# Layer-normed cross-attention, then a gated feed-forward block with quantized weights and activations

A Trainium2 kernel in raw Bass, and a series of changes to it. Each change is traced through the code, then its result is given.

`build_attention` runs a software pipeline over slots `l` and `qt`. In it TensorE works on scores, value products and a list of side jobs in two PSUM banks `J`, while ScalarE, VectorE and GpSimd split results into high and low parts. Batches 0 to 2 run in a `Fori` loop and the last one is unrolled; `xacc` collects the output projection on top of `x` and is stored to `x1` at the end of each batch. `build_ffn` then runs 73 TensorE jobs through six PSUM banks: weight transposes (`WT`), activation transposes (`YT`), gate and up products (`GU`) and down products (`DN`). ScalarE and VectorE empty those banks, quantize and multiply. Within each of the two parts, every order between engines and DMAs comes from counting semaphores such as `full`, `res_done`, `gs_done`, `job_done` and `xacc_in`.

## The inputs

The reference program's inputs, by name, type and shape:

~~~text
x: float32 [4, 512, 256]
ctx_1024: float32 [4, 1024, 256]
L0_xattn_gamma_x: float32 [256]
L0_xattn_beta_x: float32 [256]
L0_xattn_gamma_l: float32 [256]
L0_xattn_beta_l: float32 [256]
L0_xattn_Wq: float32 [256, 512]
L0_xattn_Wkv: float32 [256, 1024]
L0_xattn_Wo: float32 [512, 256]
L0_ffn_w_gate: float32 [768, 256]
L0_ffn_w_up: float32 [768, 256]
L0_ffn_w_down: float32 [256, 768]
~~~

## The kernel

This version passes the check below. Parts that the changes do not touch are left out, as marked.

~~~python
from contextlib import ExitStack
import concourse.bass as bass
from concourse import mybir
F32 = mybir.dt.float32
F32R = mybir.dt.float32r
ALU = mybir.AluOpType
ACT = mybir.ActivationFunctionType
AX = mybir.AxisListType
B, NQ, NC, D = 4, 512, 1024, 256
H, HD = 8, 64
INNER = H * HD
NK = NC + NQ
QT = NQ // 128
KT = NK // 128
PAIRS = H // 2
DK = D // 128
FF = 768
BLK = 32
EPS = 1e-5
SCALE = float(HD) ** -0.5
KC = KT // QT
def slot_jobs(l, last):
# ... lines 23 to 47 left out
FIRST_JOBS = [("LN", g, k) for g in range(3) for k in range(DK)] + [
    ("Q", 0, 0), ("K", 0, 0), ("K", 0, 2), ("K", 0, 1),
    ("V", 0, 0), ("VT", 0, 0), ("V", 0, 1), ("VT", 0, 1), ("V", 0, 2), ("VT", 0, 2)]
def count_jobs(ls, last):
    return sum(len(k) for l in ls for s in slot_jobs(l, last) for k in s)
JOBS_BEFORE = len(FIRST_JOBS) + count_jobs(range(0, 2), False)
JOBS_BATCH = count_jobs(range(2, 10), False)
assert JOBS_BEFORE % 2 == 0 and JOBS_BATCH % 2 == 0
def build_attention(nc, x, ctx_in, g_x, b_x, g_l, b_l, Wq, Wkv, Wo, cos, sin, eye, x1):
    with ExitStack() as st:
        def sb(name, shape, dt=F32):
            return st.enter_context(nc.sbuf_tensor(name, shape, dt))
        def ps(name, shape):
            return st.enter_context(nc.psum_tensor(name, shape, F32))
        def sem(name):
            return st.enter_context(nc.semaphore(name))
# ... lines 64 to 99 left out
        S = ps("S", [128, NK])
        PT = [ps(f"PT{i}", [128, NQ]) for i in range(2)]
        O = ps("O", [128, NQ])
        J = [ps(f"J{i}", [128, NQ]) for i in range(2)]
# ... lines 104 to 126 left out
        def wait(eng, s, value):
            if isinstance(value, int) and value <= 0:
                return
            eng.wait_ge(s, value)
        class Jobs:
            def __init__(self):
                self.at = 0
                self.turns_b = 0
            def take(self, b):
                c = self.at
                self.at += 1
                self.bank = (c % 2)
                self.n = c + JOBS_BATCH * b if not isinstance(b, int) else c
                self.turn = c // 2 + (JOBS_BATCH // 2) * b if not isinstance(b, int) else c // 2
                return self
        def program(eng, slot, first, batch_start=None, batch_end=None):
            jobs = Jobs()
            first(jobs)
            for l in range(0, 2):
                for qt in range(QT):
                    slot(0, l, qt, False, slot_jobs(l, False)[qt], jobs)
            assert jobs.at == JOBS_BEFORE
            with eng.Fori(0, B - 1) as b:
                if batch_start:
                    batch_start(b)
                for l in range(2, 10):
                    for qt in range(QT):
                        slot(b, l, qt, False, slot_jobs(l, False)[qt], jobs)
                if batch_end:
                    batch_end(b, jobs)
            jobs.at = JOBS_BEFORE + JOBS_BATCH * (B - 1)
            b = B - 1
            if batch_start:
                batch_start(b)
            for l in range(2, 10):
                for qt in range(QT):
                    slot(b, l, qt, True, slot_jobs(l, True)[qt], jobs)
            if batch_end:
                batch_end(b, jobs)
        def lin(b, per, const):
            return b * per + const
        def has_scores(l, last):
            return not (last and l >= H)
        def has_tiles(l, last):
            return l >= 1 and not (last and l > H)
        block = st.enter_context(nc.Block())
        @block.sync
        def _(sp):
            def load_tok(batch, grp):
                slot = grp % 2
                src = x[bass.ds(batch * QT, QT)] if grp == 0 else \
                    ctx_in[bass.ds(batch * (NC // 128) + (grp - 1) * QT, QT)]
                sp.dma_start(tok[slot][:, :, :], src.rearrange("t p d -> p t d")).then_inc(tok_in[slot], 16)
            def load_wqk(pn, p):
                wait(sp, wqk_done, pn)
                c = p % PAIRS * 128
                sp.dma_start(wraw[:, :, 0, :], Wq.rearrange("(k p) n -> p k n", p=128)[:, :, c:c + 128]).then_inc(wqk_in, 16)
                sp.dma_start(wraw[:, :, 1, :], Wkv.rearrange("(k p) n -> p k n", p=128)[:, :, c:c + 128]).then_inc(wqk_in, 16)
            def load_wv(pn, p):
                wait(sp, wv_done, pn)
                c = INNER + p % PAIRS * 128
                sp.dma_start(wraw[:, :, 2, :], Wkv.rearrange("(k p) n -> p k n", p=128)[:, :, c:c + 128]).then_inc(wv_in, 16)
            load_tok(0, 0)
            load_tok(0, 1)
            sp.dma_start(ident[:, :], eye).then_inc(const_in, 16)
            for i, (g, bt) in enumerate(((g_x, b_x), (g_l, b_l))):
                sp.dma_start(gb[:, i, 0, :], g.rearrange("(k p) -> p k", p=128), allow_slow_non_contiguous=True).then_inc(const_in, 16)
                sp.dma_start(gb[:, i, 1, :], bt.rearrange("(k p) -> p k", p=128), allow_slow_non_contiguous=True).then_inc(const_in, 16)
            load_wqk(0, 0)
            load_wv(0, 0)
            sp.dma_start(cos_s[:, :], cos).then_inc(const_in, 16)
            sp.dma_start(sin_s[:, :], sin).then_inc(const_in, 16)
            sp.dma_start(prob[0][:, 0, 0:PAIRS * D].rearrange("p (k n) -> p k n", k=PAIRS),
                         Wo.rearrange("(k p) n -> p k n", p=128)).then_inc(wo_in, 16)
            def job(b, l, last, k, j):
                kind, p, i = k
                if kind in "QK":
                    m = {("Q", 0): 0, ("K", 0): 1, ("K", 2): 2, ("K", 1): 3}[(kind, i)]
                    s = m % 2
                    if kind == "K" and i < 2:
                        wait(sp, k_step, lin(b, 4 * 2 * PAIRS, 4 * (2 * p + i + 1)))
                    else:
                        wait(sp, job_done[j.bank], j.turn + 1)
                    for h in range(2):
                        for t in range(2):
                            if kind == "Q":
                                sp.dma_start(qs[p % 2][64 * t:64 * t + 64, h, :, :].bitcast(F32),
                                             parts[s][64 * h:64 * h + 64, :, :].bitcast(F32)).then_inc(dealt[s], 16)
                            else:
                                sp.dma_start(keys[p % 2][64 * t:64 * t + 64, h, i * NQ:(i + 1) * NQ].bitcast(F32),
                                             parts[s][64 * h:64 * h + 64, t, :].bitcast(F32)).then_inc(dealt[s], 16)
                if kind == "LN" and p == 0 and i == DK - 1:
                    wait(sp, job_ready, j.n + 1)
                    nb = b + 1 if l is not None else 0
                    load_tok(nb, 2)
            def slot(b, l, qt, last, js, jobs):
                if qt == 0 and l % 2 == 1 and not (last and l // 2 + 2 >= PAIRS):
                    load_wqk(lin(b, PAIRS, l // 2 + 2), l // 2 + 2)
                if qt == 0 and l % 2 == 0 and not (last and l // 2 + 1 >= PAIRS):
                    load_wv(lin(b, PAIRS, l // 2 + 1), l // 2 + 1)
                for ks in js:
                    for k in ks:
                        job(b, l, last, k, jobs.take(b))
            def first(jobs):
                for k in FIRST_JOBS:
                    job(0, None, False, k, jobs.take(0))
                load_wqk(1, 1)
            def batch_start(b):
                wait(sp, x1_out, b * 16)
                sp.dma_start(xacc[:, :, :], x[bass.ds(b * QT, QT)].rearrange("t p d -> p t d")).then_inc(xacc_in, 16)
                if not isinstance(b, int):
                    wait(sp, s_ready, lin(b, 4 * H, 4 * 2 + 1))
                    load_tok(b + 1, 0)
                    load_tok(b + 1, 1)
            def batch_end(b, jobs):
                c = jobs.at - 1
                wait(sp, job_done[c % 2], (c // 2 + 1 + (JOBS_BATCH // 2) * b) if not isinstance(b, int) else c // 2 + 1)
                wait(sp, job_done[(c - 1) % 2], ((c - 1) // 2 + 1 + (JOBS_BATCH // 2) * b) if not isinstance(b, int) else (c - 1) // 2 + 1)
                sp.dma_start(x1[bass.ds(b * QT, QT)].rearrange("t p d -> p t d"), xacc[:, :, :]).then_inc(x1_out, 16)
            program(sp, slot, first, batch_start, batch_end)
            sp.wait_ge(x1_out, 16 * B)
        @block.tensor
        def _(pe):
            def three(out, lh, ll, rh, rl, n=DK):
                steps = [(a, c, k) for k in range(n) for a, c in ((lh, rh), (ll, rh), (lh, rl))]
                for i, (a, c, k) in enumerate(steps):
                    mm = pe.matmul(out, a(k), c(k), start=i == 0, stop=i == len(steps) - 1)
                return mm
            def job(b, l, k, j):
                kind, p, i = k
                wait(pe, job_done[j.bank], j.turn)
                out = J[j.bank]
                if kind == "LN":
                    nb = b + 1 if l is not None else 0
                    wait(pe, tok_done, nb * 3 + p + 1)
                    for t in range(QT):
                        mm = pe.transpose(out[:, t * 128:(t + 1) * 128], tok[p % 2][:, t, i * 128:(i + 1) * 128], ident[:, :])
                elif kind in "QKV":
                    pn = lin(b, PAIRS, p)
                    w = {"Q": 0, "K": 1, "V": 2}[kind]
                    wait(pe, wv_done if kind == "V" else wqk_done, pn + 1)
                    nb = b + p // PAIRS
                    grp = {"Q": 1, "K": (2, 3, 1)[i], "V": 3}[kind]
                    wait(pe, xn_done, nb * (3 * DK) + DK * grp)
                    c = NC if kind == "Q" else i * NQ
                    mm = three(out[:, :], lambda k: wh[:, k, w, :], lambda k: wl[:, k, w, :],
                               lambda k: xnh[:, k, c:c + NQ], lambda k: xnl[:, k, c:c + NQ])
                elif kind == "VT":
                    wait(pe, job_done[v_bank[0]], v_turn[0])
                    for t in range(4):
                        mm = pe.transpose(out[:, t * 128:(t + 1) * 128], vt[:, t * 128:(t + 1) * 128], ident[:, :])
                elif kind == "RB":
                    wait(pe, rb_done, lin(b, PAIRS, p + 1))
                    for t in range(QT):
                        mm = pe.transpose(out[:, t * 128:(t + 1) * 128], oc[:, t * 128:(t + 1) * 128], ident[:, :])
                elif kind == "WO":
                    wait(pe, ol_done, lin(b, PAIRS, p + 1))
                    for t in range(2):
                        qt = 2 * i + t
                        mm = three(out[:, t * D:(t + 1) * D], lambda k: oh[:, qt * 128:(qt + 1) * 128],
                                   lambda k: ol[:, qt * 128:(qt + 1) * 128],
                                   lambda k: woh[:, p % PAIRS, :], lambda k: wol[:, p % PAIRS, :], 1)
                if kind == "V":
                    v_bank[0], v_turn[0] = j.bank, j.turn + 1
                mm.then_inc(job_ready, 1)
            v_bank, v_turn = [0], [0]
            def values(g, c, kt, h, par):
                wait(pe, pl_done, c + 1)
                if kt == 0:
                    wait(pe, os_done, g)
                v = vals[par][:, kt, h, :, :].rearrange("p a d -> p (a d)")
                pe.matmul(O[:, :], v, pth[:, kt % 2, :], start=kt == 0, stop=False)
                pe.matmul(O[:, :], v, ptl[:, kt % 2, :], start=False, stop=kt == KT - 1).then_inc(pv_done, 1)
# ... lines 300 to 333 left out
            def first(jobs):
                wait(pe, const_in, 16 * 7)
                for k in FIRST_JOBS:
                    job(0, None, k, jobs.take(0))
            program(pe, slot, first)
        @block.scalar
        def _(act):
            def split_wqk(pn):
                wait(act, wqk_in, 32 * (pn + 1))
                nc.scalar.activation(wh[:, :, 0:2, :], wraw[:, :, 0:2, :], ACT.Copy).then_inc(wqk_hi, 1)
            def split_wv(pn):
                wait(act, wv_in, 16 * (pn + 1))
                nc.scalar.activation(wh[:, :, 2, :], wraw[:, :, 2, :], ACT.Copy).then_inc(wv_hi, 1)
            def job(b, l, k, j):
                kind, p, i = k
                src = J[j.bank]
                if kind == "LN":
                    nb = b + 1 if l is not None else 0
                    wait(act, job_ready, j.n + 1)
                    g = 1 if p == 0 else 0
                    col = NC if p == 0 else (p - 1) * NQ
                    nc.scalar.activation(xnh[:, i, col:col + NQ], src[:, :], ACT.Identity, scale=gb[:, g, 0, i:i + 1],
                                         bias=gb[:, g, 1, i:i + 1]).then_inc(xn_hi, 1)
                elif kind == "Q" or (kind == "K" and i == 2):
                    wait(act, job_ready, j.n + 1)
                    m = 0 if kind == "Q" else 2
                    wait(act, dealt[0], lin(b, 64 * 2 * PAIRS, 64 * (2 * p + m // 2)))
                    nc.scalar.activation(parts[0][:, 0, :], src[:, :], ACT.Copy,
                                         scale=SCALE if kind == "Q" else 1.0).then_inc(part_hi, 1)
                elif kind == "K":
                    wait(act, job_ready, j.n + 1)
                    wait(act, k_step, lin(b, 4 * 2 * PAIRS, 4 * (2 * p + i)))
                    for q in range(4):
                        o = q ^ 1
                        mm = nc.scalar.activation(rot[32 * q:32 * q + 32, :], src[32 * o:32 * o + 32, :], ACT.Copy)
                    mm.then_inc(rot_done, 1)
                elif kind == "V":
                    wait(act, job_ready, j.n + 1)
                    nc.scalar.activation(vt[:, :], src[:, :], ACT.Copy).then_inc(job_done[j.bank], 1)
                elif kind == "VT":
                    wait(act, job_ready, j.n + 1)
                    nc.scalar.activation(vals[p % 2][:, 4 * i:4 * i + 4, :, 0, :],
                                         src[:, :].rearrange("p (k h d) -> p k h d", k=4, h=2), ACT.Copy).then_inc(v_hi, 1)
                elif kind == "RB":
                    wait(act, job_done[j.bank], j.turn + 1)
                    nc.scalar.activation(oh[:, :], osum[:, :], ACT.Copy).then_inc(oh_done, 1)
            def leading(b, c, kt):
                wait(act, t_ready, c + 1)
                wait(act, pv_done, c - 1)
                nc.scalar.activation(pth[:, kt % 2, :], PT[kt % 2][:, :], ACT.Copy).then_inc(ph_done, 1)
            def slot(b, l, qt, last, js, jobs):
                for k in range(KC):
                    kt = KC * qt + k
                    if has_tiles(l, last):
                        leading(b, lin(b, KT * H, KT * (l - 1) + kt), kt)
                    if qt == 0 and k == 0 and l >= 2:
                        g = lin(b, H, l - 2)
                        h = l % 2
                        wait(act, pv_done, lin(b, KT * H, KT * (l - 1)))
                        wait(act, os_done, g)
                        nc.scalar.activation(oc[64 * h:64 * h + 64, :], O[64 - 64 * h:128 - 64 * h, :], ACT.Copy).then_inc(oc_done, 1)
                    for kk in js[k]:
                        job(b, l, kk, jobs.take(b))
                    if k == 1 and has_scores(l, last):
                        t = lin(b, 4 * H, 4 * l + qt)
                        wait(act, max_done, t + 1)
                        nc.scalar.activation(prob[l % 2][:, qt, :], S[:, :], ACT.Exp, bias=nmax[:, (4 * l + qt) % 8:(4 * l + qt) % 8 + 1],
                                             accum_out=sums[:, l // 2 % 2, qt, l % 2:l % 2 + 1]).then_inc(exp_done, 1)
                if qt == 1 and l % 2 == 1 and not (last and l // 2 + 2 >= PAIRS):
                    split_wqk(lin(b, PAIRS, l // 2 + 2))
                if qt == 1 and l % 2 == 0 and not (last and l // 2 + 1 >= PAIRS):
                    split_wv(lin(b, PAIRS, l // 2 + 1))
# ... lines 406 to 419 left out
        def _(dve):
            def stats(batch, grp):
                s = grp % 2
                n = batch * 3 + grp
# ... lines 424 to 434 left out
            def job(b, l, k, j):
                kind, p, i = k
                src = J[j.bank]
                done = job_done[j.bank]
                if kind == "LN":
                    nb = b + 1 if l is not None else 0
                    n = nb * (3 * DK) + DK * p + i
                    g = 1 if p == 0 else 0
                    wait(dve, xn_hi, n + 1)
                    wait(dve, xn_done, n)
                    dve.tensor_scalar(fb[:, :], src[:, :], gb[:, g, 0, i:i + 1], gb[:, g, 1, i:i + 1],
                                      ALU.mult, ALU.add).then_inc(done, 1)
                elif kind == "Q":
                    wait(dve, part_hi, lin(b, 2 * PAIRS, 2 * p + 1))
                    dve.scalar_tensor_tensor(parts[0][:, 1, :], src[:, :], SCALE, parts[0][:, 0, :].bitcast(F32),
                                             ALU.mult, ALU.subtract).then_inc(done, 1)
                elif kind == "K" and i == 2:
                    wait(dve, part_hi, lin(b, 2 * PAIRS, 2 * p + 2))
                    dve.tensor_tensor(parts[0][:, 1, :], src[:, :], parts[0][:, 0, :].bitcast(F32),
                                      ALU.subtract).then_inc(done, 1)
                elif kind == "K":
                    wait(dve, rot_done, lin(b, 2 * PAIRS, 2 * p + i + 1))
                    dve.tensor_tensor(kcos[:, :], src[:, :], cos_s[:, i * NQ:(i + 1) * NQ], ALU.mult).then_inc(done, 1)
                elif kind == "VT":
                    wait(dve, v_hi, lin(b, 3 * PAIRS, 3 * p + i + 1))
                    v = vals[p % 2]
                    dve.tensor_tensor(v[:, 4 * i:4 * i + 4, :, 1, :], src[:, :].rearrange("p (k h d) -> p k h d", k=4, h=2),
                                      v[:, 4 * i:4 * i + 4, :, 0, :].bitcast(F32), ALU.subtract).then_inc(done, 1)
                elif kind == "RB":
                    wait(dve, job_ready, j.n + 1)
                    dve.tensor_tensor(osum[:, :], src[:, :], osum[:, :], ALU.mult).then_inc(done, 1)
                elif kind == "WO":
                    wait(dve, job_ready, j.n + 1)
                    if p == 0:
                        wait(dve, xacc_in, lin(b, 16, 16))
                    dve.tensor_tensor(xacc[:, 2 * i:2 * i + 2, :], src[:, :].rearrange("p (t d) -> p t d", t=2),
                                      xacc[:, 2 * i:2 * i + 2, :], ALU.add).then_inc(done, 1)
            def slot(b, l, qt, last, js, jobs):
                if has_scores(l, last):
                    t = lin(b, 4 * H, 4 * l + qt)
                    c = (4 * l + qt) % 8
                    wait(dve, s_ready, t + 1)
                    dve.tensor_reduce(nmax[:, c:c + 1], S[:, :], AX.X, ALU.max, negate=True).then_inc(max_done, 1)
                for k in range(KC):
                    kt = KC * qt + k
                    if has_tiles(l, last):
                        c = lin(b, KT * H, KT * (l - 1) + kt)
                        wait(dve, ph_done, c + 1)
                        dve.tensor_tensor(ptl[:, kt % 2, :], PT[kt % 2][:, :], pth[:, kt % 2, :].bitcast(F32),
                                          ALU.subtract).then_inc(pl_done, 1)
                    if qt == 0 and k == 0 and l >= 2:
                        h = l % 2
                        wait(dve, oc_done, lin(b, H, l - 1))
                        dve.tensor_tensor(osum[64 * h:64 * h + 64, :], O[64 * h:64 * h + 64, :], oc[64 * h:64 * h + 64, :],
                                          ALU.add).then_inc(os_done, 1)
                        if h == 1:
                            p = (l - 3) // 2
# ... lines 492 to 512 left out
        def _(pool):
            STEPS = 11
            def carrier():
                pool.tensor_tensor(carry[:, 1:2], negh[:, 0:1], negh[:, 0:1], ALU.mult)
            def norm(batch, grp):
                s = grp % 2
                n0 = batch * STEPS + (0, 7, 9)[grp]
                var = mv[:, s, :, 1]
                ve, r1, w, w2, w3, r2 = (lnt[:, i, :] for i in range(6))
                wait(pool, mv_done, batch * 3 + grp + 1)
                wait(pool, tok_done, batch * 3 + grp)
                carrier()
                pool.tensor_scalar(ve, var, EPS, None, ALU.add).then_inc(ln_step, 1)
# ... lines 526 to 529 left out
                if grp == 0:
                    pool.tensor_tensor(w, r1, r1, ALU.mult).then_inc(ln_step, 1)
                    wait(pool, ln_step, n0 + 3)
                    pool.tensor_tensor(w2, w, var, ALU.mult).then_inc(ln_step, 1)
                    wait(pool, ln_step, n0 + 4)
                    carrier()
                    pool.tensor_scalar(w3, w2, EPS, None, ALU.add).then_inc(ln_step, 1)
                    wait(pool, ln_step, n0 + 5)
                    pool.tensor_tensor(r2, w3, negh[:, :], ALU.pow).then_inc(ln_step, 1)
                    wait(pool, ln_step, n0 + 6)
                    pool.tensor_tensor(w, r1, r2, ALU.mult).then_inc(ln_step, 1)
                    r = w
                wait(pool, ln_step, n0 + (7 if grp == 0 else 2))
# ... lines 543 to 547 left out
            def split_wqk(pn):
                wait(pool, wqk_hi, pn + 1)
                pool.tensor_tensor(wl[:, :, 0:2, :], wraw[:, :, 0:2, :], wh[:, :, 0:2, :].bitcast(F32), ALU.subtract).then_inc(wqk_done, 1)
            def split_wv(pn):
                wait(pool, wv_hi, pn + 1)
                pool.tensor_tensor(wl[:, :, 2, :], wraw[:, :, 2, :], wh[:, :, 2, :].bitcast(F32), ALU.subtract).then_inc(wv_done, 1)
            def job(b, l, k, j):
                kind, p, i = k
                if kind == "LN":
                    nb = b + 1 if l is not None else 0
                    col = NC if p == 0 else (p - 1) * NQ
                    wait(pool, job_done[j.bank], j.turn + 1)
                    pool.tensor_tensor(xnl[:, i, col:col + NQ], fb[:, :], xnh[:, i, col:col + NQ].bitcast(F32),
                                       ALU.subtract).then_inc(xn_done, 1)
                elif kind == "K" and i < 2:
                    n = lin(b, 4 * 2 * PAIRS, 4 * (2 * p + i))
                    wait(pool, rot_done, lin(b, 2 * PAIRS, 2 * p + i + 1))
                    pool.tensor_tensor(rot[:, :], rot[:, :], sin_s[:, i * NQ:(i + 1) * NQ], ALU.mult).then_inc(k_step, 1)
                    wait(pool, k_step, n + 1)
                    wait(pool, job_done[j.bank], j.turn + 1)
                    pool.tensor_tensor(kcos[:, :], kcos[:, :], rot[:, :], ALU.add).then_inc(k_step, 1)
                    wait(pool, k_step, n + 2)
                    wait(pool, dealt[1], lin(b, 64 * 2 * PAIRS, 64 * (2 * p + i)))
                    carrier()
                    pool.tensor_copy(parts[1][:, 0, :], kcos[:, :]).then_inc(k_step, 1)
                    wait(pool, k_step, n + 3)
                    pool.tensor_tensor(parts[1][:, 1, :], kcos[:, :], parts[1][:, 0, :].bitcast(F32), ALU.subtract).then_inc(k_step, 1)
                elif kind == "RB":
                    wait(pool, oh_done, lin(b, PAIRS, p + 1))
                    pool.tensor_tensor(ol[:, :], osum[:, :], oh[:, :].bitcast(F32), ALU.subtract).then_inc(ol_done, 1)
            def slot(b, l, qt, last, js, jobs):
                if qt == 0 and l >= 2 and l % 2 == 1:
                    wait(pool, os_done, lin(b, H, l - 1))
                    wait(pool, rinv_done, lin(b, PAIRS, (l - 1) // 2))
                    carrier()
                    pool.tensor_copy(oc[:, :].rearrange("p (a d) -> p a d", d=HD),
                                     rinv[:, :].unsqueeze(2).to_broadcast([128, 2 * QT, HD])).then_inc(rb_done, 1)
                for ks in js:
                    for k in ks:
# ... lines 587 to 598 left out
            def first(jobs):
# ... lines 600 to 606 left out
                pool.tensor_tensor(wol[:, :, :], prob[0][:, 0, 0:PAIRS * D].rearrange("p (k n) -> p k n", k=PAIRS),
                                   woh[:, :, :].bitcast(F32), ALU.subtract).then_inc(wo_done, 1)
                wait(pool, const_in, 16 * 7)
                for k in FIRST_JOBS:
# ... lines 611 to 615 left out
MAGIC = 1.5 * 2.0 ** 23
QMAX = 32767.0
NT = B * NQ // 128
TOK = B * NQ
OT = FF // 128
NW = 2 * OT * D + DK * FF
def build_ffn(nc, x1, Wg, Wu, Wd, eye, out):
    with ExitStack() as st:
        def sb(name, shape, dt=F32):
            return st.enter_context(nc.sbuf_tensor("f_" + name, shape, dt))
        def sem(name):
            return st.enter_context(nc.semaphore("f_" + name))
# ... lines 628 to 632 left out
        U = sb("U", [128, OT * TOK])
        G = sb("G", [128, OT * TOK])
# ... lines 635 to 643 left out
        rstd = sb("rstd", [128, NT])
        wsc = sb("wsc", [128, 2, NW // BLK])
        pmax = sb("pmax", [128, 4])
        part = sb("part", [128, 6, 24])
        one = sb("one", [1, 8])
        sc = sb("sc", [128, 8])
        rs = sb("rs", [128, 8])
        tmp = sb("tmp", [128, 8])
        magic = sb("magic", [128, 2])
        bank = [st.enter_context(nc.psum_tensor(f"f_bank{i}", [128, 512], F32)) for i in range(6)]
        mrow = st.enter_context(nc.psum_tensor("f_mrow", [128, 512], F32))
        mcol = st.enter_context(nc.psum_tensor("f_mcol", [128, 512], F32))
        w_in, id_in = sem("w_in"), sem("id_in")
        x_in = [sem(f"x_in{i}") for i in range(4)]
        chain = sem("chain")
        var_done, rstd_step, cst = sem("var_done"), sem("rstd_step"), sem("cst")
        w_done = sem("w_done")
        y_done = sem("y_done")
        job_ready = sem("job_ready")
        hi_done = sem("hi_done")
        full = [sem(f"full{i}") for i in range(6)]
        yt_done = sem("yt_done")
        yq_done = sem("yq_done")
        pmax_done, mrow_done, one_done, mcol_done, sc_done = (sem(n) for n in ("pmax_done", "mrow_done", "one_done", "mcol_done", "sc_done"))
        gu_done = sem("gu_done")
        gq_done, sig_done, gs_done = sem("gq_done"), sem("sig_done"), sem("gs_done")
# ... lines 670 to 673 left out
        Y = G[:, 0:NT * D]
        WT_J = [("WT", i) for i in range(9)]
        YT_J = [("YT", i) for i in range(DK * TOK // 512)]
        GU_J = [("GU", g, o, n) for g in range(2) for o in range(OT) for n in range(TOK // 512)]
        DN_J = [("DN", i) for i in range(TOK // 256)]
        ALL = WT_J + YT_J + GU_J + DN_J
        index = {k: n for n, k in enumerate(ALL)}
        def bank_of(k):
            return index[k] % 6
        def turn_of(k):
            return index[k] // 6
        Y_, GATE, UP, GS, OO = range(5)
        block = st.enter_context(nc.Block())
        @block.sync
        def _(sp):
            for i, (src, off, n) in enumerate(((Wg, 0, OT * D), (Wu, OT * D, OT * D), (Wd, 2 * OT * D, DK * FF))):
                sp.dma_start(wq[:, off:off + n].rearrange("p (t n) -> p t n", t=src.shape[0] // 128),
                             src.rearrange("(t p) n -> p t n", p=128)).then_inc(w_in, 16)
            for i in range(4):
                sp.dma_start(xs[:, 4 * i:4 * i + 4, :], x1[4 * i:4 * i + 4].rearrange("t p d -> p t d")).then_inc(x_in[i], 16)
            sp.dma_start(ident[:, :], eye).then_inc(id_in, 16)
            for i in range(len(DN_J)):
                sp.wait_ge(res_done, i + 1)
                sp.dma_start(out[2 * i:2 * i + 2].rearrange("t p d -> p t d"), xs[:, 2 * i:2 * i + 2, :]).then_inc(out_done, 16)
            sp.wait_ge(out_done, 16 * len(DN_J))
        @block.tensor
        def _(pe):
            def largest(i):
                pe.wait_ge(pmax_done, i + 1)
                pe.transpose(mrow[0:1, 0:128], pmax[:, 0:1], ident[:, :]).then_inc(mrow_done, 1)
                pe.wait_ge(one_done, i + 1)
                pe.matmul(mcol[:, 0:1], ones[0:1, :], one[0:1, 0:1], start=True, stop=True).then_inc(mcol_done, 1)
            def free(k):
                if k[0] == "DN" and k[1] >= 6:
                    pe.wait_ge(res_done, k[1] - 5)
                elif turn_of(k):
                    pe.wait_ge(full[bank_of(k)], turn_of(k))
                return bank[bank_of(k)]
            pe.wait_ge(id_in, 16)
            pe.wait_ge(cst, 3)
            pe.wait_ge(w_done, 1)
            for k in WT_J:
                o = free(k)
                for t in range(4):
                    n = 4 * k[1] + t
                    if n < 24:
                        kt, g, ot = n // 12, n // 6 % 2, n % 6
                        src = wt[:, (g * OT + ot) * D + kt * 128:][:, 0:128]
# ... lines 722 to 758 left out
        def _(act):
# ... lines 760 to 764 left out
            for k in YT_J:
                kt, c = k[1] % DK, k[1] // DK
                act.wait_ge(job_ready, index[k] + 1)
                nc.scalar.activation(yt[:, kt * TOK + c * 512:][:, 0:512], bank[bank_of(k)][:, :], ACT.Copy).then_inc(full[bank_of(k)], 1)
            act.wait_ge(cst, 3)
            def evacuate(k):
                _, g, ot, n = k
                act.wait_ge(job_ready, index[k] + 1)
                if k == ("GU", 0, 0, 0):
                    act.wait_ge(yt_done, 1)
                nc.scalar.activation((G, U)[g][:, ot * TOK + n * 512:][:, 0:512], bank[bank_of(k)][:, :], ACT.Copy).then_inc(full[bank_of(k)], 1)
            for k in GU_J[:len(GU_J) // 2]:
                evacuate(k)
# ... lines 778 to 781 left out
            for o in range(OT):
                act.wait_ge(gq_done, o + 1)
                if o >= 2:
                    act.wait_ge(gs_done, o - 1)
                nc.scalar.activation(yt[:, o % 2 * TOK:][:, 0:TOK], G[:, o * TOK:(o + 1) * TOK], ACT.Sigmoid,
                                     scale=sc[:, GATE:GATE + 1]).then_inc(sig_done, 1)
                for k in ups[:4]:
                    evacuate(k)
# ... lines 790 to 801 left out
        def _(pool):
            pool.memset(negh[:, :], -0.5).then_inc(cst, 1)
            pool.memset(ones[:, :], 1.0).then_inc(cst, 1)
            pool.memset(magic[:, 0:1], MAGIC).then_inc(cst, 1)
            pool.wait_ge(cst, 3)
            pool.wait_ge(var_done, 1)
            pool.tensor_scalar(ve[:, :], mv[:, :, 1], EPS, None, ALU.add).then_inc(rstd_step, 1)
            pool.wait_ge(rstd_step, 1)
            pool.tensor_tensor(rstd[:, :], ve[:, :], negh[:, :], ALU.pow).then_inc(rstd_step, 1)
        @block.vector
        def _(dve):
            steps = [0]
            def link(ins):
                ins.then_inc(chain, 1)
                steps[0] += 1
                dve.wait_ge(chain, steps[0])
            def scale(i, src, factor):
                link(dve.tensor_reduce(one_in, src, AX.X, ALU.max))
                if i:
                    dve.wait_ge(mcol_done, i)
                dve.tensor_copy(pmax[:, 0:1], one_in).then_inc(pmax_done, 1)
                dve.wait_ge(mrow_done, i + 1)
                dve.tensor_reduce(one[0:1, 0:1], mrow[0:1, 0:128], AX.X, ALU.max).then_inc(one_done, 1)
                dve.wait_ge(mcol_done, i + 1)
                if factor is None:
                    link(dve.tensor_scalar(sc[:, i:i + 1], mcol[:, 0:1], 1.0 / QMAX, 1e-12, ALU.mult, ALU.max))
                    dve.reciprocal(rs[:, i:i + 1], sc[:, i:i + 1]).then_inc(sc_done, 1)
                else:
                    link(dve.tensor_scalar(tmp[:, 1:2], mcol[:, 0:1], factor, 1.0 / QMAX, ALU.mult, ALU.mult))
                    link(dve.tensor_scalar(sc[:, i:i + 1], tmp[:, 1:2], 1e-12, None, ALU.max))
                    link(dve.reciprocal(tmp[:, 2:3], sc[:, i:i + 1]))
                    dve.tensor_scalar(rs[:, i:i + 1], tmp[:, 2:3], factor, None, ALU.mult).then_inc(sc_done, 1)
                dve.wait_ge(sc_done, i + 1)
            one_in = tmp[:, 0:1]
            for t in range(NT):
                if t % 4 == 0:
                    dve.wait_ge(x_in[t // 4], 16)
                ins = dve.bn_stats(stat[:, t, :], xs[:, t, :])
            link(ins)
            for t in range(NT):
                ins = dve.bn_aggr(mv[:, t, :], stat[:, t, :])
            ins.then_inc(var_done, 1)
            dve.wait_ge(w_in, 48)
            blocks = wq.rearrange("p (n k) -> p n k", k=BLK)
            tb = wt.rearrange("p (n k) -> p n k", k=BLK)
            link(dve.tensor_reduce(wsc[:, 0, :], blocks, AX.X, ALU.max, apply_absolute_value=True))
            link(dve.tensor_scalar(wsc[:, 0, :], wsc[:, 0, :], 1.0 / 7.0, 1e-12, ALU.mult, ALU.max))
            link(dve.reciprocal(wsc[:, 1, :], wsc[:, 0, :]))
            link(dve.tensor_tensor(tb, blocks, wsc[:, 1, :].unsqueeze(2).to_broadcast([128, NW // BLK, BLK]), ALU.mult))
            link(dve.tensor_scalar(wt, wt, MAGIC, MAGIC, ALU.add, ALU.subtract))
            link(dve.tensor_scalar(wt, wt, -8.0, 7.0, ALU.max, ALU.min))
            dve.tensor_tensor(tb, tb, wsc[:, 0, :].unsqueeze(2).to_broadcast([128, NW // BLK, BLK]), ALU.mult).then_inc(w_done, 1)
            dve.wait_ge(rstd_step, 2)
            dve.wait_ge(var_done, 1)
            for t in range(NT):
                ins = dve.tensor_scalar(Y[:, t * D:(t + 1) * D], xs[:, t, :], mv[:, t, 0:1], rstd[:, t:t + 1],
                                        ALU.subtract, ALU.mult)
                if t % 4 == 3:
                    ins.then_inc(y_done, 1)
            for k in WT_J:
                dve.wait_ge(hi_done, k[1] + 1)
                n = k[1] * 512
                hi, lo = (wgh[:, n:n + 512], wgl[:, n:n + 512]) if n < DK * 2 * FF else \
                    (wdh[:, n - DK * 2 * FF:][:, 0:512], wdl[:, n - DK * 2 * FF:][:, 0:512])
                dve.tensor_tensor(lo, bank[bank_of(k)][:, :], hi.bitcast(F32), ALU.subtract).then_inc(full[bank_of(k)], 1)
            dve.wait_ge(y_done, 4)
            link(dve.tensor_reduce(part[:, Y_, 0:1], Y, AX.X, ALU.max, apply_absolute_value=True))
            scale(Y_, part[:, Y_, 0:1], None)
            for k in YT_J:
                dve.wait_ge(full[bank_of(k)], turn_of(k) + 1)
            for c in range(TOK // 512):
                for kt in range(DK):
                    v = slice(kt * TOK + c * 512, kt * TOK + c * 512 + 512)
                    link(dve.tensor_scalar(yt[:, v], yt[:, v], rs[:, Y_:Y_ + 1], MAGIC, ALU.mult, ALU.add))
                    link(dve.tensor_scalar(yh[:, v], yt[:, v], MAGIC, None, ALU.subtract))
                    dve.scalar_tensor_tensor(yl[:, v], yt[:, v], MAGIC, yh[:, v].bitcast(F32), ALU.subtract, ALU.subtract).then_inc(yq_done, 1)
            dve.memset(tmp[:, 4:5], 0.0).then_inc(yt_done, 1)
            def chunk_max(k):
                _, g, ot, n = k
                dve.wait_ge(full[bank_of(k)], turn_of(k) + 1)
                return dve.tensor_reduce(part[:, 1 + g, ot * 4 + n:ot * 4 + n + 1], (G, U)[g][:, ot * TOK + n * 512:][:, 0:512],
                                         AX.X, ALU.max, apply_absolute_value=True)
            half = len(GU_J) // 2
            for k in GU_J[:half]:
                ins = chunk_max(k)
            link(ins)
            scale(GATE, part[:, 1, :], sc[:, Y_:Y_ + 1])
            ups = list(GU_J[half:])
            def gate_product(o):
                g = G[:, o * TOK:(o + 1) * TOK]
                sg = yt[:, o % 2 * TOK:][:, 0:TOK]
                dve.wait_ge(sig_done, o + 1)
                link(dve.tensor_scalar(sg, sg, 65536.0, MAGIC, ALU.mult, ALU.add))
                link(dve.tensor_scalar(sg, sg, MAGIC, 65535.0, ALU.subtract, ALU.min))
                dve.tensor_tensor(g, g, sg, ALU.mult).then_inc(gs_done, 1)
                dve.wait_ge(gs_done, o + 1)
                return dve.tensor_reduce(part[:, 3, o:o + 1], g, AX.X, ALU.max, apply_absolute_value=True)
            for o in range(OT):
                g = G[:, o * TOK:(o + 1) * TOK]
                link(dve.tensor_scalar(g, g, rs[:, GATE:GATE + 1], MAGIC, ALU.mult, ALU.add))
                dve.tensor_scalar(g, g, MAGIC, None, ALU.subtract).then_inc(gq_done, 1)
                for k in ups[:4]:
                    chunk_max(k)
                ups = ups[4:]
                if o:
                    gate_product(o - 1)
            link(gate_product(OT - 1))
            scale(UP, part[:, 2, :], sc[:, Y_:Y_ + 1])
            link(dve.tensor_scalar(tmp[:, 3:4], sc[:, GATE:GATE + 1], 1.0 / 65536.0, None, ALU.mult))
            scale(GS, part[:, 3, 0:OT], tmp[:, 3:4])
            for o in range(OT):
                g, u = G[:, o * TOK:(o + 1) * TOK], U[:, o * TOK:(o + 1) * TOK]
                dve.wait_ge(uq_done, o + 1)
                link(dve.tensor_scalar(u, u, MAGIC, None, ALU.subtract))
                link(dve.tensor_scalar(g, g, rs[:, GS:GS + 1], MAGIC, ALU.mult, ALU.add))
                link(dve.scalar_tensor_tensor(g, g, MAGIC, u, ALU.subtract, ALU.mult))
                ins = dve.tensor_reduce(part[:, 4, o:o + 1], g, AX.X, ALU.max, apply_absolute_value=True)
            link(ins)
            link(dve.tensor_scalar(tmp[:, 3:4], sc[:, GS:GS + 1], sc[:, UP:UP + 1], None, ALU.mult))
            scale(OO, part[:, 4, 0:OT], tmp[:, 3:4])
            def residual(k):
                i = k[1]
                dve.wait_ge(job_ready, index[k] + 1)
                xv = xs[:, 2 * i:2 * i + 2, :]
                dve.scalar_tensor_tensor(xv, bank[bank_of(k)][:, :].rearrange("p (t d) -> p t d", t=2), sc[:, OO:OO + 1], xv,
                                         ALU.mult, ALU.add).then_inc(res_done, 1)
            for i in range(len(DN_J)):
                v = G[:, :].rearrange("p (o t) -> p o t", o=OT)[:, :, i * 256:(i + 1) * 256]
# ... lines 930 to 933 left out
                link(dve.tensor_scalar(h, v, MAGIC, None, ALU.subtract))
                dve.scalar_tensor_tensor(lo, v, MAGIC, h.bitcast(F32), ALU.subtract, ALU.subtract).then_inc(oparts_done, 1)
                if i >= 1:
                    residual(DN_J[i - 1])
            residual(DN_J[-1])
_INS = ["x", "ctx_1024", "L0_xattn_gamma_x", "L0_xattn_beta_x", "L0_xattn_gamma_l", "L0_xattn_beta_l",
        "L0_xattn_Wq", "L0_xattn_Wkv", "L0_xattn_Wo", "L0_ffn_w_gate", "L0_ffn_w_up", "L0_ffn_w_down"]
def kernel(**inputs):
# ... lines 942 to 949 left out
    arrays["in_cos"] = np.tile(np.cos(theta), (4, 1)).astype(np.float32)
    arrays["in_sin"] = np.concatenate([-np.sin(theta), np.sin(theta)] * 2, 0).astype(np.float32)
    arrays["in_eye"] = np.eye(128, dtype=np.float32)
    ap = {n: nc.dram_tensor(n, a.shape, F32, kind="ExternalInput").ap() for n, a in arrays.items()}
    out = nc.dram_tensor("out", (B, NQ, D), F32, kind="ExternalOutput").ap()
    x1 = nc.dram_tensor("x1", (NT, 128, D), F32, kind="Internal").ap()
    a = [ap[f"in_{n}"] for n in _INS]
    def tiles(t):
        return t.rearrange("b (t p) d -> (b t) p d", p=128)
# ... lines 959 to 964 left out
~~~

## The check

Each version is built for the chip and then run in the instruction-level simulator with its race detector on. The run must end, and the outputs must be finite and agree with the reference within bounds. A version can fail by a data race (a PSUM bank conflict among them), a semaphore race, a deadlock, NaN or inf, wrong values, a read of memory that it has not written, or a refusal by the build. The simulator fills memory that was never written with NaN and refuses most reads of bytes that still belong to an earlier tile.

## Change 1, to the kernel above

~~~diff
--- before.py
+++ after.py
@@ -704,9 +704,7 @@
                 pe.wait_ge(one_done, i + 1)
                 pe.matmul(mcol[:, 0:1], ones[0:1, :], one[0:1, 0:1], start=True, stop=True).then_inc(mcol_done, 1)
             def free(k):
-                if k[0] == "DN" and k[1] >= 6:
-                    pe.wait_ge(res_done, k[1] - 5)
-                elif turn_of(k):
+                if turn_of(k):
                     pe.wait_ge(full[bank_of(k)], turn_of(k))
                 return bank[bank_of(k)]
             pe.wait_ge(id_in, 16)
@@ -887,25 +885,25 @@
             link(ins)
             scale(GATE, part[:, 1, :], sc[:, Y_:Y_ + 1])
             ups = list(GU_J[half:])
-            def gate_product(o):
-                g = G[:, o * TOK:(o + 1) * TOK]
-                sg = yt[:, o % 2 * TOK:][:, 0:TOK]
-                dve.wait_ge(sig_done, o + 1)
-                link(dve.tensor_scalar(sg, sg, 65536.0, MAGIC, ALU.mult, ALU.add))
-                link(dve.tensor_scalar(sg, sg, MAGIC, 65535.0, ALU.subtract, ALU.min))
-                dve.tensor_tensor(g, g, sg, ALU.mult).then_inc(gs_done, 1)
-                dve.wait_ge(gs_done, o + 1)
-                return dve.tensor_reduce(part[:, 3, o:o + 1], g, AX.X, ALU.max, apply_absolute_value=True)
             for o in range(OT):
                 g = G[:, o * TOK:(o + 1) * TOK]
                 link(dve.tensor_scalar(g, g, rs[:, GATE:GATE + 1], MAGIC, ALU.mult, ALU.add))
                 dve.tensor_scalar(g, g, MAGIC, None, ALU.subtract).then_inc(gq_done, 1)
                 for k in ups[:4]:
-                    chunk_max(k)
+                    ins = chunk_max(k)
                 ups = ups[4:]
-                if o:
-                    gate_product(o - 1)
-            link(gate_product(OT - 1))
+            link(ins)
+            for o in range(OT):
+                g = G[:, o * TOK:(o + 1) * TOK]
+                sg = yt[:, o % 2 * TOK:][:, 0:TOK]
+                dve.wait_ge(sig_done, o + 1)
+                dve.wait_ge(gq_done, o + 1)
+                link(dve.tensor_scalar(sg, sg, 65536.0, MAGIC, ALU.mult, ALU.add))
+                link(dve.tensor_scalar(sg, sg, MAGIC, 65535.0, ALU.subtract, ALU.min))
+                dve.tensor_tensor(g, g, sg, ALU.mult).then_inc(gs_done, 1)
+                dve.wait_ge(gs_done, o + 1)
+                ins = dve.tensor_reduce(part[:, 3, o:o + 1], g, AX.X, ALU.max, apply_absolute_value=True)
+            link(ins)
             scale(UP, part[:, 2, :], sc[:, Y_:Y_ + 1])
             link(dve.tensor_scalar(tmp[:, 3:4], sc[:, GATE:GATE + 1], 1.0 / 65536.0, None, ALU.mult))
             scale(GS, part[:, 3, 0:OT], tmp[:, 3:4])
~~~

The change makes `free` wait on `full` for every reused bank, and moves the gate products out of the gate loop into a second loop after it. Two things are to be checked: whether `full` reaches `turn_of(k)` for the last `DN` jobs, and whether the first loop's `chunk_max` waits can be met before any `gs_done` increment.

`DN` job `i` has `index` 65 + i. Every printed evacuation of an earlier job raises its bank's `full` once, while `residual` raises `res_done` only. Indices 5, 11, ..., 59 give `full[5]` ten increments, and `DN` 6 (index 71, bank 5, turn 11) asks for 11. That wait cannot be met, but it stands behind all 48 `GU` jobs, and the streams stop among those.

ACT's trip `o` = 2 waits for `gs_done` at 1, and only then runs its Sigmoid and the `evacuate(k)` calls of `for k in ups[:4]`. DVE's first loop calls `chunk_max` on all 24 up chunks and holds no `gs_done` increment; the first increment now follows the whole loop.

Up chunks that ACT takes from trip 2 on lie behind its wait. If the lines left out before ACT's loop copy at most eight chunks, chunk 16 is one: index 17 + 24 + 16 = 57, bank 3, turn 9. DVE needs `full[3]` at 10, and only that evacuation supplies the tenth. DVE waits for ACT's copy, ACT waits for DVE's product, and neither queue can pass its own wait.

Verdict: it deadlocks.

Result: the version deadlocked.

~~~text
DeadlockException: Deadlock detected!
simulate(): machine quiescent with 20 timeline(s) still parked — deadlock:
  core 0 I-6999: parked on SemWait { wait: SyncWait { sync_type: semaphore, id: 179, ant_name: Some("f_res_done"), wait_mode: sem_ge_imm, wait_value: Some(1), wait_reg: None }, receive_overhead_ns: 0 }
  core 0 I-7484: parked on SemWait { wait: SyncWait { sync_type: semaphore, id: 161, ant_name: Some("f_full3"), wait_mode: sem_ge_imm, wait_value: Some(10), wait_reg: None }, receive_overhead_ns: 12 }
  core 0 I-7939: parked on SemWait { wait: SyncWait { sync_type: semaphore, id: 174, ant_name: Some("f_gs_done"), wait_mode: sem_ge_imm, wait_value: Some(1), wait_reg: None }, receive_overhead_ns: 8 }
[cut]
~~~

## Change 2, to the kernel above

~~~diff
--- before.py
+++ after.py
@@ -186,6 +186,8 @@
                 wait(sp, wv_done, pn)
                 c = INNER + p % PAIRS * 128
                 sp.dma_start(wraw[:, :, 2, :], Wkv.rearrange("(k p) n -> p k n", p=128)[:, :, c:c + 128]).then_inc(wv_in, 16)
+            def load_xacc(batch):
+                sp.dma_start(xacc[:, :, :], x[bass.ds(batch * QT, QT)].rearrange("t p d -> p t d")).then_inc(xacc_in, 16)
             load_tok(0, 0)
             load_tok(0, 1)
             sp.dma_start(ident[:, :], eye).then_inc(const_in, 16)
@@ -231,9 +233,8 @@
                 for k in FIRST_JOBS:
                     job(0, None, False, k, jobs.take(0))
                 load_wqk(1, 1)
+                load_xacc(0)
             def batch_start(b):
-                wait(sp, x1_out, b * 16)
-                sp.dma_start(xacc[:, :, :], x[bass.ds(b * QT, QT)].rearrange("t p d -> p t d")).then_inc(xacc_in, 16)
                 if not isinstance(b, int):
                     wait(sp, s_ready, lin(b, 4 * H, 4 * 2 + 1))
                     load_tok(b + 1, 0)
~~~

The change moves the `xacc` load into `load_xacc`, calls it for batch 0 in `first`, and drops the load and its `x1_out` wait from `batch_start`. Two things are to be checked: whether `xacc` holds batch `b` of `x` when that batch's `WO` jobs add to it, and whether `xacc_in` reaches `lin(b, 16, 16)` in every batch.

`load_xacc(0)` in `first` is the only call left, so `x` is read into `xacc` once, for batch 0. The `WO` jobs of batch 0 add to it and `batch_end` stores it to `x1`. Nothing reloads it afterwards, so batch 1 would add its products to the finished sums of batch 0. That is a second fault, with wrong values as its effect, but the counting stops the kernel before any such add.

`xacc_in` gains 16 from that one load. DVE's `WO` job with `p == 0` waits for `lin(b, 16, 16)`, which is 16 in batch 0 and 32 in batch 1. SP's program has no other line that raises `xacc_in`, so it stays at 16.

In batch 1 DVE stops at this wait. The `job_done` increment of that `WO` job never comes, nor any later `pl_done` from DVE's stream. PE, which waits on both, runs dry. SP's `batch_end` for batch 1 waits for `job_done` of the last two jobs. No engine holds an instruction that could lift `xacc_in` to 32, so all of them stay parked.

Verdict: it deadlocks.

Result: the version deadlocked.

~~~text
DeadlockException: Deadlock detected!
simulate(): machine quiescent with 18 timeline(s) still parked — deadlock:
  The program has branches, so an instruction said to be still to come may never run.
  Core 0: DVE is stuck at I-5484 (TensorTensor, kernel.py:471): xacc_in (Sem142) is 16 and must be >= 32. Everything found on this core that adds to it has run; SP I-90 (DMACopy, kernel.py:190) is the last in program order.
  Core 0: PE is stuck at I-1160 (Matmult, kernel.py:299): pl_done (Sem134) is 128 and must be >= 129. DVE I-5329 (TensorTensor, kernel.py:484) adds 1 on each pass of its loop, and DVE is stuck in that loop at I-5484; 179 more instructions would add to it.
  Cor
~~~

## Change 3, to the kernel above

~~~diff
--- before.py
+++ after.py
@@ -186,6 +186,8 @@
                 wait(sp, wv_done, pn)
                 c = INNER + p % PAIRS * 128
                 sp.dma_start(wraw[:, :, 2, :], Wkv.rearrange("(k p) n -> p k n", p=128)[:, :, c:c + 128]).then_inc(wv_in, 16)
+            def load_xacc(batch):
+                sp.dma_start(xacc[:, :, :], x[bass.ds(batch * QT, QT)].rearrange("t p d -> p t d")).then_inc(xacc_in, 16)
             load_tok(0, 0)
             load_tok(0, 1)
             sp.dma_start(ident[:, :], eye).then_inc(const_in, 16)
@@ -231,9 +233,8 @@
                 for k in FIRST_JOBS:
                     job(0, None, False, k, jobs.take(0))
                 load_wqk(1, 1)
+                load_xacc(0)
             def batch_start(b):
-                wait(sp, x1_out, b * 16)
-                sp.dma_start(xacc[:, :, :], x[bass.ds(b * QT, QT)].rearrange("t p d -> p t d")).then_inc(xacc_in, 16)
                 if not isinstance(b, int):
                     wait(sp, s_ready, lin(b, 4 * H, 4 * 2 + 1))
                     load_tok(b + 1, 0)
@@ -243,6 +244,9 @@
                 wait(sp, job_done[c % 2], (c // 2 + 1 + (JOBS_BATCH // 2) * b) if not isinstance(b, int) else c // 2 + 1)
                 wait(sp, job_done[(c - 1) % 2], ((c - 1) // 2 + 1 + (JOBS_BATCH // 2) * b) if not isinstance(b, int) else (c - 1) // 2 + 1)
                 sp.dma_start(x1[bass.ds(b * QT, QT)].rearrange("t p d -> p t d"), xacc[:, :, :]).then_inc(x1_out, 16)
+                if not isinstance(b, int):
+                    sp.wait_ge(x1_out, b * 16 + 16)
+                    load_xacc(b + 1)
             program(sp, slot, first, batch_start, batch_end)
             sp.wait_ge(x1_out, 16 * B)
         @block.tensor
~~~

The change loads `xacc` for batch 0 in `first` and for each later batch at the end of the preceding `batch_end`, instead of in `batch_start`. Two things are to be checked: whether each `load_xacc` overwrites `xacc` only after the store to `x1` has read it, and whether `xacc_in` counts one load per batch as `lin(b, 16, 16)` expects.

In `batch_end`, SP waits for `job_done` of the last two jobs, one in each bank of `J`. PE reuses a bank only after its previous turn is counted, so all `WO` adds of the batch have finished. SP then issues the store of `xacc`, which adds 16 to `x1_out`, and runs `sp.wait_ge(x1_out, b * 16 + 16)`. The count stood at 16b before that store, and no other store is in flight, so the wait passes only when all 16 increments of this store are in. The store has then read `xacc` completely, and `load_xacc(b + 1)` may overwrite it. The load in `first` precedes every use.

`first` loads once and the `Fori` body loads for `b` = 0, 1 and 2, which makes four loads and 64 counts. The `WO` waits ask for 16, 32, 48 and 64. Load `b + 1` is issued only after batch `b`'s `WO` jobs, the first of which waited for `16 * b + 16`. Two loads are therefore never in flight together, and each wait proves its own load. The unrolled last batch loads nothing further.

Verdict: it passes the check.

Result: the version passed the check.

## Change 4, on top of change 3

~~~diff
--- before.py
+++ after.py
@@ -391,10 +391,8 @@
                     if has_tiles(l, last):
                         leading(b, lin(b, KT * H, KT * (l - 1) + kt), kt)
                     if qt == 0 and k == 0 and l >= 2:
-                        g = lin(b, H, l - 2)
                         h = l % 2
                         wait(act, pv_done, lin(b, KT * H, KT * (l - 1)))
-                        wait(act, os_done, g)
                         nc.scalar.activation(oc[64 * h:64 * h + 64, :], O[64 - 64 * h:128 - 64 * h, :], ACT.Copy).then_inc(oc_done, 1)
                     for kk in js[k]:
                         job(b, l, kk, jobs.take(b))
~~~

The change removes the ScalarE wait on `os_done` before the copy from `O` into `oc`, leaving the wait on `pv_done`. Two things are to be checked: whether `pv_done` at that count implies that VectorE has read the earlier contents of that half of `oc`, and whether the `RB` transposes of `oc` are complete before the copy overwrites it.

ACT's copy in slot `l` waits for `pv_done` at `KT * (l - 1)` plus 96 per batch. `values` raises `pv_done` behind `wait(pe, pl_done, c + 1)`, so the last tile of slot `l - 1` needed DVE's `ptl` subtract at `qt` 3, `k` 2. In DVE's stream that follows slot `l - 1`'s add at `qt` 0, which raises `os_done` to the removed value `lin(b, H, l - 2)`. Slot `l - 2`'s add, which read this half, is earlier still. VectorE's queue is strict FIFO by the Trainium skill's page "PSUM — Partial Sum Buffer", so `pv_done` implies the dropped condition. For `l` = 2 the preceding slot is `l` = 9 of the batch before, with count 8b; in batch 0 it is `l` = 1, which has no add, and the count is 0.

For even `l`, Pool fills `oc` in slot `l - 1` behind that same `os_done` value, and the `RB` transposes wait for `rb_done`, so the dropped wait did not cover them. ACT's own `RB` job waits for `job_done`, raised by DVE's multiply after the transposes. That multiply needs `osum` before the next slot's add rewrites it, so `RB` stands in an earlier slot, and ACT passes its wait before this copy.

Verdict: it passes the check.

Result: the version passed the check.
